# A change to a kernel

A Trainium2 kernel in raw Bass. Each change is traced through the code before it is run; then its result is given, and at the end why.

## The inputs

The reference program's inputs, by name, type and shape:

~~~text
x: float32 [8, 96, 64, 64]
L0_conv_in_proj_w: float32 [384, 96]
L0_conv_conv_w: float32 [192, 1, 4]
L0_conv_conv_b: float32 [192]
L0_conv_x_proj_w: float32 [38, 192]
L0_conv_dt_proj_w: float32 [192, 6]
L0_conv_dt_proj_b: float32 [192]
L0_conv_A_log: float32 [192, 16]
L0_conv_D: float32 [192]
L0_conv_out_proj_w: float32 [96, 192]
L0_conv_ln_gamma: float32 [96]
L0_conv_ln_beta: float32 [96]
L1_attn_Wqkv: float32 [96, 288]
L1_attn_bqkv: float32 [288]
L1_attn_Wff: float32 [96, 96]
L1_attn_bff: float32 [96]
L1_ffn_W1: float32 [384, 96]
L1_ffn_b1: float32 [384]
L1_ffn_W2: float32 [96, 384]
L1_ffn_b2: float32 [96]
~~~

## The kernel

This version passes the check below. Parts that the changes do not touch are left out, as marked.

~~~python
import numpy as np
import concourse.bass as bass
from concourse import mybir
from contextlib import ExitStack
B, C, L = 8, 96, 4096
INNER, STATE, TAPS, RANK = 192, 16, 4, 6
HEADS, HIDDEN = 6, 384
T = 512
CH = L // T
HALO = TAPS - 1
S = T + 1
LOW = 128
HIGH = INNER - LOW
NSUB = 4
QUADS = 6
QUAD = 4
BLOCKS = QUADS * QUAD
LEAD = 2
ROW = C * L // 128
GT = ROW // CH
FIRST = 3
ZS = 3
XS = 3
LINEAR = 40.0
H = T // 2
W2 = T + H
SPIN = 256
AHEAD = 2
# ... lines 29 to 34 stand in the diff
NDA = 2
FEED_PE = [("apply", 0), ("up1", 4), ("down", 5), ("var", 2), ("up0", 3), ("up2", 3), ("cen", 1)]
FEED_ACT = [("hc1", 4), ("yc", 5), ("ln", 2), ("rs", 2), ("hc0", 3), ("sq", 1), ("hc2", 3)]
FEED_DVE = [("q8", 3), ("x2", 0), ("hb0", 4), ("hb2", 4), ("hb1", 4), ("h8", 4), ("yb", 5)]
OVER = 1
def build(nc, I, cols, out):
    f32, f16 = mybir.dt.float32, mybir.dt.float16
    fp8 = mybir.dt.float8e5
    ALU = mybir.AluOpType
# ... lines 44 to 46 left out
    with ctx:
# ... lines 48 to 51 left out
        def sem(name):
            return ctx.enter_context(nc.semaphore(name))
        LAST = B * CH - 1
# ... lines 55 to 65 left out
        def place(k):
            return (k if known(k) else k.c) % CH
        def there(k):
            return not known(k) or 0 <= k <= LAST
        def early(k):
            return not known(k) or 0 <= k <= LAST - CH
        def leading(k):
            return 0 < k < CH + 1
        def inside(k):
# ... lines 75 to 80 stand in the diff
            return k * per + more if known(k) else k.first[per] + (k.c * per + more)
        def kept(k):
            return count(k, 16, 16 * (CH + 2) + 16)
        class Progress:
            def __init__(self, name, per=1, exists=there):
                self.sem, self.per, self.exists = sem(name), per, exists
            def at(self, k, n=None):
                return count(k, self.per, LEAD * self.per + (self.per if n is None else n))
        class ByBatch(Progress):
            def at(self, k, n=None):
                return batch(k) * self.per + (LEAD * self.per + (self.per if n is None else n))
        class Ahead(Progress):
            def at(self, k):
                return count(k, 1, LEAD + 1 - FIRST * CH)
        R = sb("R", [128, QUADS, QUAD, S])
        flat = R[:, :, :, :].rearrange("p s q t -> p (s q t)")
        gx = [flat[:, n * ROW:(n + 1) * ROW].rearrange("p (k t) -> p k t", t=T) for n in range(FIRST)]
        stage = flat[:, FIRST * ROW:QUADS * QUAD * S]
# ... lines 99 to 113 left out
        wz, cb, dsk, wx, one_row, dtw = (W[n] for n in ("wz_in", "conv_b", "D", "wx", "one_row", "dtw"))
# ... lines 115 to 142 left out
        Bs = sb("Bs", [128, 2, 2, T])
# ... lines 144 to 147 left out
        us = sb("us", [128, QUADS, T])
        D = sb("D", [128, NDBU, QUAD, T + 1])[:, :, :, 0:T]
        bc_d = nc.dram_tensor("bc_d", (2, 2, STATE, T), f32).ap()
        lo_d = nc.dram_tensor("lo_d", (2, 2, 32, QUAD, T), f32).ap()
# ... lines 152 to 176 left out
        Y, PB, G0, G1, G2, G3 = bank("Y"), bank("PB"), bank("G0"), bank("G1"), bank("G2"), bank("G3")
# ... lines 178 to 180 left out
        gx_in = [sem("gx_in0"), sem("gx_in1"), sem("gx_in2"), sem("gx_in3")]
        g_stats = sem("g_stats")
        s_in = sem("s_in")
        passed = sem("passed")
        x_in, xq_in = sem("x_in"), sem("xq_in")
        bc_out, sp_out = sem("bc_out"), [sem("dl_out"), sem("du_out")]
        b_in = [sem("b_in0"), sem("b_in1")]
        c_in = [sem("c_in0"), sem("c_in1")]
# ... lines 189 to 194 stand in the diff
        x1_in, th_in = sem("x1_in"), sem("th_in")
        late_x, late_t = sem("late_x"), sem("late_t")
        normed = Progress("normed")
        gset = ByBatch("gset")
        gn_mean, gn_dev = Ahead("gn_mean"), Ahead("gn_dev")
        gn_aggr, gn_mm, gn_act = ByBatch("gn_aggr"), ByBatch("gn_mm", 2), ByBatch("gn_act", 6, later)
        front_mm = Progress("front_mm", 4)
        front_ev = Progress("front_ev", 4)
        silued = Progress("silued", 2)
        back_mm = Progress("back_mm", 3)
        st_done = Progress("st_done")
        sp_done = Progress("sp_done", 3)
        dl_done, du_done = Progress("dl_done"), Progress("du_done")
        exp_done = Progress("exp_done", BLOCKS)
        b_put = Progress("b_put", 3)
        dbu_d, dbu_p = Progress("dbu_d", 3), Progress("dbu_p", 3)
        scanned = Progress("scanned", BLOCKS)
        hc_done = Progress("hc_done", QUADS)
        summed = Progress("summed", QUADS)
        skipped = Progress("skipped")
        gated = Progress("gated", 2)
        post_mm = Progress("post_mm", 6)
        post_act = Progress("post_act", 5)
        post_ln = Progress("post_ln", 2)
        post_dve = Progress("post_dve", 4)
        fold_mm, fold_ev = ByBatch("fold_mm", 4), ByBatch("fold_ev", 4, early)
        f_apply, last_tokens = sem("f_apply"), sem("last_tokens")
        f_x2, f_cen, f_sq, f_var = (Progress(n, 1, inside) for n in ("f_x2", "f_cen", "f_sq", "f_var"))
        f_ln, f_rs, f_q8 = (Progress(n, 1, inside) for n in ("f_ln", "f_rs", "f_q8"))
        f_up, f_h16, f_hb, f_h8 = (
# ... lines 225 to 233 stand in the diff
            for s in sems:
                eng.sem_inc(s.sem, LEAD * s.per)
        block = ctx.enter_context(nc.Block())
        def own_wait(eng):
            eng.sem_inc(passed, 1)
        EXP_LN, SILU = "natural_log_exp_and_others", "silu_and_others"
        PERS = (1, 2, 3, 4, 5, 6, 16, BLOCKS, 32)
        def iterations(eng, iteration, begin=-AHEAD, end=LAST + 1 + ON):
            for g in range(begin, end):
                iteration(g)
        def freed(progress, k, n=None):
            if not progress.exists(k):
# ... lines 246 to 251 stand in the diff
            for s in range(len(ks) + max(lag for _, lag in order)):
                for name, lag in order:
                    if 0 <= s - lag < len(ks):
                        steps[name](ks[s - lag])
        LEFT = list(range(LAST + 1 - CH - OVER, LAST + 1))
        LATE_CEN, LATE_VAR, LATE_UP, LATE_APPLY, LATE_DOWN = (G0, G1), G2, (DA[0], DA[1], Y), PB, G3
        def x1_of(m):
            if known(m) and m == LAST:
                return x1[:, :]
            return xt[:, m % XS, :] if early(m) else tx[:, place(m), :]
        def tokens_of(m):
            if known(m) and m == LAST:
# ... lines 264 to 269 left out
        def low(buf, s):
            return buf[:, 0:QUAD, :]
        def high(buf):
            return buf[:, QUAD:QUADS, :].unsqueeze(1).to_broadcast([128, 2, 2, T])
        def shaped(quad, s):
            return quad if s in LOWS else quad.rearrange("p (w i) t -> p w i t", i=2)
        def of_states(buf, s):
            if s in LOWS:
                h, w = LOWS[s]
                return buf[:, h, w, :].unsqueeze(1).to_broadcast([128, QUAD, T])
            return buf[:, HIGHS[s], :, :].unsqueeze(2).to_broadcast([128, 2, 2, T])
# ... lines 281 to 283 left out
        def _(sp_eng):
# ... lines 285 to 307 left out
            def load_stats(k):
                sp_eng.wait_ge(gn_dev.sem, gn_dev.at(k - 1))
# ... lines 310 to 312 left out
            def keep_x1(k):
                if not known(k) or k < LAST:
                    sp_eng.wait_ge(post_dve.sem, post_dve.at(k, 2))
# ... lines 316 to 318 left out
            def keep_th(k):
                if not known(k) or k < LAST:
                    sp_eng.wait_ge(post_dve.sem, post_dve.at(k, 3))
# ... lines 322 to 324 left out
            def spill_bc(k):
                sp_eng.wait_ge(st_done.sem, st_done.at(k))
                if there(k - 2):
                    for n in range(2):
                        sp_eng.wait_ge(b_in[n], count(k - 2, 16, 16))
                        sp_eng.wait_ge(c_in[n], count(k - 2, 16, 16))
# ... lines 331 to 336 left out
            def spill(k, w):
                done, src, spread_in = ((dl_done, dl, d_in), (du_done, du, u_in))[w]
                p = place(k) % 2
                sp_eng.wait_ge(done.sem, done.at(k))
                if there(k - 2):
                    for n in range(2):
                        sp_eng.wait_ge(spread_in[n], count(k - 2, 16, 16))
                sp_eng.dma_start(lo_d[p, w].rearrange("e i t -> (e i) t"), src[:, part(0)]).then_inc(sp_out[w], 16)
                spill_high(p, w, src)
            def first_spills():
# ... lines 347 to 349 left out
                for w, done, src in ((0, dl_done, dl), (1, du_done, du)):
                    sp_eng.wait_ge(done.sem, done.at(0))
                    sp_eng.sem_inc(sp_out[w], 16)
                    spill_high(0, w, src)
            def copies(src, n):
                return src.rearrange("e i t -> e (i t)").unsqueeze(1).to_broadcast([32, NSUB, n * T])
            def spread(k, w, n, dst, landed):
# ... lines 357 to 359 left out
                else:
                    sp_eng.wait_ge(sp_out[w], count(k, 48, 48))
                if n == 0:
                    sp_eng.dma_start(dst[:, 0:QUAD, :], copies(lo_d[p, w], QUAD)).then_inc(landed[0], 16)
                else:
                    sp_eng.dma_start(dst[:, QUAD:QUADS, :], copies(hi_d[p, w], 2)).then_inc(landed[1], 16)
            def spread_delta(k, n):
                sp_eng.wait_ge(exp_done.sem, exp_done.at(k - 1, (4, 6)[n] * QUAD))
                spread(k, 0, n, ds, d_in)
            def spread_du(k, n):
                if n == 0:
                    sp_eng.wait_ge(dbu_d.sem, dbu_d.at(k - 1))
                sp_eng.wait_ge(dbu_p.sem, dbu_p.at(k - 1, 1 + 2 * n))
                spread(k, 1, n, us, u_in)
# ... lines 374 to 376 left out
            def load_b(k, n):
                sp_eng.wait_ge(bc_out, count(k, 16, 16))
                sp_eng.wait_ge(dbu_d.sem, dbu_d.at(k - 1, 2 + n))
                sp_eng.wait_ge(dbu_p.sem, dbu_p.at(k - 1, 2 + n))
                sp_eng.dma_start(Bs[:, n, :, :].rearrange("p w t -> p (w t)"),
                                 states(place(k) % 2, 0, n)).then_inc(b_in[n], 16)
            def load_c(k, n):
                sp_eng.wait_ge(bc_out, count(k, 16, 16))
# ... lines 385 to 400 left out
            def store(m):
                sp_eng.wait_ge(f_out.sem, f_out.at(m))
# ... lines 403 to 405 left out
            def load_late():
                sp_eng.wait_ge(summed.sem, summed.at(LAST))
                sp_eng.wait_ge(x1_out, kept(LAST - 1))
                sp_eng.wait_ge(th_out, kept(LAST - 1))
# ... lines 410 to 413 left out
            def iteration(g):
# ... lines 415 to 461 left out
                if known(g) and g == LAST + 1:
                    load_late()
            iterations(sp_eng, iteration)
            for m in LEFT[OVER:]:
                sp_eng.wait_ge(f_out.sem, f_out.at(m))
                t = place(m) * T
                sp_eng.dma_start(out[batch(m), :, t:t + T], x1_of(m)).then_inc(o_out, 16)
            sp_eng.wait_ge(o_out, kept(LAST))
        @block.gpsimd
        def _(pool):
            credit(nc.gpsimd, by_pool)
            def first_delta_u():
                pool.wait_ge(dl_low, 1)
                pool.wait_ge(silued.sem, silued.at(0, 1))
                nc.gpsimd.tensor_tensor(du[:, part(0)], dl[:, part(0)], u[:, 0, part(0)], ALU.mult).then_inc(du_low, 1)
                pool.wait_ge(dl_done.sem, dl_done.at(0))
                nc.gpsimd.tensor_tensor(du[:, part(1)], dl[:, part(1)], u[:, 0, part(1)], ALU.mult).then_inc(du_done.sem, 1)
            def delta_u(k):
# ... lines 480 to 482 left out
                    pool.wait_ge(low_out[1], 16)
                pool.wait_ge(dl_done.sem, dl_done.at(k))
                pool.wait_ge(silued.sem, silued.at(k, 1))
                if there(k - 1):
                    pool.wait_ge(sp_out[1], count(k - 1, 48, 48))
                nc.gpsimd.tensor_tensor(du[:, :], dl[:, :], u[:, place(k) % 2, :], ALU.mult)\
                    .then_inc(du_done.sem, 1)
            def inputs(k, s, done=dbu_p.sem):
# ... lines 491 to 496 stand in the diff
                pool.wait_ge(scanned.sem, scanned.at(k, QUAD * (s + 1)))
                pool.wait_ge(c_in[pair(s)], count(k, 16, 16))
                nc.gpsimd.tensor_tensor(shaped(R[:, s, :, 0:T], s), shaped(R[:, s, :, 1:S], s), of_states(Cs, s),
                                        ALU.mult).then_inc(hc_done.sem, 1)
            def iteration(g):
                if there(g - 1):
                    product(g - 1, 5)
                if there(g):
# ... lines 505 to 518 left out
            def late_result(m):
                pool.wait_ge(f_yb.sem, f_yb.at(m))
                pool.wait_ge(f_x2.sem, f_x2.at(m))
                nc.gpsimd.tensor_tensor(x1_of(m), y16[:, :], x1_of(m), ALU.add).then_inc(f_out.sem, 1)
# ... lines 523 to 525 left out
        def _(act):
            credit(nc.scalar, by_act)
# ... lines 528 to 534 left out
            def chunk_mean(k):
                act.wait_ge(s_in, count(k, 16, 16 - 16 * FIRST * CH))
                if place(k) == 0:
                    act.wait_ge(gn_aggr.sem, gn_aggr.at(k - CH))
                i, j = place(k) // 2, 3 * (place(k) % 2)
                nc.scalar.activation(xg[:, :], xg[:, :], ACT.Identity, scale=1.0 / GT,
                                     accum_out=bsa[:, i, j + 1:j + 2]).then_inc(gn_mean.sem, 1)
            def chunk_dev(k):
                act.wait_ge(gn_mean.sem, gn_mean.at(k))
                i, j = place(k) // 2, 3 * (place(k) % 2)
                nc.scalar.activation(xg[:, :], xg[:, :], ACT.Square, scale=-1.0 * GT, bias=bsa[:, i, j + 1:j + 2],
                                     accum_out=bsa[:, i, j + 2:j + 3]).then_inc(gn_dev.sem, 1)
            def group_square(k, src, n):
                if n == 1:
                    act.wait_ge(gn_mm.sem, gn_mm.at(k, 1))
                    nc.scalar.activation(gt[:, 0:1], src[:, 0:1], ACT.Square).then_inc(gn_act.sem, 1)
                else:
                    act.wait_ge(gn_act.sem, gn_act.at(k, 1))
                    nc.scalar.activation(gt[:, 1:2], gt[:, 0:1], ACT.Identity,
                                         bias=mv[:, batch(k) % FIRST, 1:2]).then_inc(gn_act.sem, 1)
                    nc.scalar.activation(gt[0:C, 2:3], src[0:C, 1:2], ACT.Identity,
                                         scale=-1.0).then_inc(gn_act.sem, 1)
            def group_scale(k, src, n):
                if n == 1:
                    act.wait_ge(gn_mm.sem, gn_mm.at(k, 2))
                    nc.scalar.activation(gt[0:C, 3:4], src[0:C, 0:1], ACT.Ln,
                                         bias=epsn[0:C, :]).then_inc(gn_act.sem, 1)
                elif n == 2:
                    act.wait_ge(gn_act.sem, gn_act.at(k, 4))
                    nc.scalar.activation(gsc[:, :], gt[0:C, 3:4], ACT.Exp, scale=-0.5).then_inc(gn_act.sem, 1)
                else:
                    act.wait_ge(gn_act.sem, gn_act.at(k, 5))
                    nc.scalar.activation(gsh[:, :], gt[0:C, 2:3], ACT.Identity,
                                         scale=gsc[:, :]).then_inc(gn_act.sem, 1)
            for n in range(1, 3):
                group_square(0, G0, n)
            for n in range(1, 4):
                group_scale(0, G1, n)
            def set_batch(k):
                act.wait_ge(gn_act.sem, gn_act.at(k))
                nc.scalar.copy(cgs[:, 0:1], gsc[:, :])
                nc.scalar.copy(cgs[:, 1:2], gsh[:, :]).then_inc(gset.sem, 1)
                act.wait_ge(gset.sem, gset.at(k))
            def norm(k):
                if place(k) == 0:
                    set_batch(k)
                act.wait_ge(x_in, count(k, 16, 16))
                lo = HALO if place(k) == 0 else 0
                if lo:
                    act.wait_ge(front_mm.sem, front_mm.at(k - 1))
                    nc.scalar.copy(un[:, 0:HALO], zero[0:C, 0:HALO])
                nc.scalar.activation(un[:, lo:], un[:, lo:], ACT.Identity, bias=cgs[:, 1:2],
                                     scale=cgs[:, 0:1]).then_inc(normed.sem, 1)
            def front_evac(k, n, src):
                evac(k, n, src, n + 1)
            def evac(k, n, src, after):
                act.wait_ge(front_mm.sem, front_mm.at(k, after))
                if n == 0:
                    act.wait_ge(silued.sem, silued.at(k - 1, 1 if k == 1 else None))
                if n in (0, 3):
                    v = n // 3
                    nc.scalar.activation(raw[:, 0, part(v)], src[:, 0:T - H * v], ACT.Identity,
                                         bias=cb[:, v:v + 1]).then_inc(front_ev.sem, 1)
                else:
                    v = n - 1
                    nc.scalar.copy(raw[:, 1, part(v)], src[:, 0:T - H * v]).then_inc(front_ev.sem, 1)
            def silu_u(k, after=None):
                act.wait_ge(front_ev.sem, front_ev.at(k, after))
                act.wait_ge(skipped.sem, skipped.at(k - 2))
                act.wait_ge(du_done.sem, du_done.at(k - 2))
                nc.scalar.activation(u[:, place(k) % 2, :], raw[:, 0, :], ACT.Silu).then_inc(silued.sem, 1)
            def silu(k):
                silu_u(k)
                if there(k - ZS):
                    act.wait_ge(gated.sem, gated.at(k - ZS))
                nc.scalar.activation(z[:, k % ZS, :], raw[:, 1, :], ACT.Silu).then_inc(silued.sem, 1)
                nc.scalar.preload_act_table_set(EXP_LN)
            def state_rows(k, src):
                act.wait_ge(back_mm.sem, back_mm.at(k, 1))
                act.wait_ge(back_mm.sem, back_mm.at(k - 1))
                if there(k - 1):
                    act.wait_ge(bc_out, count(k - 1, 16, 16))
                nc.scalar.activation(st[:, :], src[:, :], ACT.Identity, bias=one_row).then_inc(st_done.sem, 1)
            def parts(k, v, src):
                act.wait_ge(back_mm.sem, back_mm.at(k, 2 + v))
                act.wait_ge(du_done.sem, du_done.at(k - 1))
                if there(k - 1):
                    act.wait_ge(sp_out[0], count(k - 1, 48, 48))
                if k == 1:
                    act.wait_ge(low_out[0], 16)
                nc.scalar.activation(dl[:, part(v)], src[:, 0:T - H * v], ACT.Exp).then_inc(sp_done.sem, 1)
            def softplus(k):
                act.wait_ge(sp_done.sem, sp_done.at(k, 2))
                nc.scalar.activation(dl[:, :], dl[:, :], ACT.Ln, bias=1.0).then_inc(sp_done.sem, 1)
            def put_b(k, s):
                if k == 0 and s == 1:
                    return
                h, w = LOWS[s]
# ... lines 633 to 640 stand in the diff
                    act.wait_ge(d_in[0 if s in LOWS else 1], count(k, 16, 16))
                act.wait_ge(scanned.sem, scanned.at(k, j + 1 - NDA))
                i = q if s in LOWS else QUAD + q % 2
                nc.scalar.activation(DA[j % NDA][:, :], ds[:, i, :], ACT.Exp,
                                     scale=A[:, j:j + 1]).then_inc(exp_done.sem, 1)
            def square(k, n, src):
                act.wait_ge(post_mm.sem, post_mm.at(k, 1 + 2 * n))
                act.wait_ge(post_mm.sem, post_mm.at(k, 2) if n else post_mm.at(k - 1, 4))
                nc.scalar.activation(sq[:, :], src[0:C, :], ACT.Square).then_inc(post_act.sem, 1)
            def inv_ln(k, n, src):
                act.wait_ge(post_mm.sem, post_mm.at(k, 2 + 2 * n))
                act.wait_ge(post_dve.sem, post_dve.at(k, 1) if n else post_dve.at(k - 1, 3))
                nc.scalar.activation(rs[:, :], src[0:C, :], ACT.Ln, bias=epsn[0:C, :]).then_inc(post_ln.sem, 1)
            def inv_std(k, n):
                act.wait_ge(post_ln.sem, post_ln.at(k, n + 1))
                nc.scalar.activation(rs[:, :], rs[:, :], ACT.Exp, scale=-0.5).then_inc(post_act.sem, 1)
            def token_copy(k, src):
                act.wait_ge(post_mm.sem, post_mm.at(k, 5))
                act.wait_ge(post_mm.sem, post_mm.at(k - 1, 6))
                nc.scalar.copy(tT[:, :, 0:C], src[:, 0:4 * C].rearrange("p (a c) -> p a c", c=C))\
                    .then_inc(post_act.sem, 1)
# ... lines 662 to 665 left out
            def inv_ln_x2(m, src):
                act.wait_ge(f_var.sem, f_var.at(m))
                act.wait_ge(f_q8.sem, f_q8.at(m - 1))
# ... lines 669 to 672 left out
            def hidden(m, n, src):
                act.wait_ge(f_up.sem, f_up.at(m, n + 1))
                act.wait_ge(f_h8.sem, f_h8.at(m - 1))
                nc.scalar.copy(h16[:, n, :], src[:, :]).then_inc(f_h16.sem, 1)
# ... lines 677 to 684 left out
                nc.scalar.activation(h8[:, :, :], h16[:, :, :], ACT.Relu, saturate=False).then_inc(f_h8.sem, 1)
            def output(m, src):
                act.wait_ge(f_down.sem, f_down.at(m))
                act.wait_ge(f_out.sem, f_out.at(m - 1))
                nc.scalar.copy(y16[:, :], src[0:C, :]).then_inc(f_y16.sem, 1)
            def output_bias(m):
                act.wait_ge(f_y16.sem, f_y16.at(m))
                nc.scalar.activation(y16[:, :], y16[:, :], ACT.Identity, bias=b2q[:, :]).then_inc(f_yb.sem, 1)
# ... lines 693 to 708 stand in the diff
                    group_square(g + 3, PB, 1)
                    group_square(g + 3, PB, 2)
                decay(g, 1, 3)
# ... lines 712 to 719 stand in the diff
                    group_scale(g + 3, PB, 3)
                put_b(g, 3)
                decay(g, 2, 2)
                square(g - 1, 0, G1)
                decay(g, 2, 3)
                norm(g + 2)
                inv_ln(g - 1, 0, G3)
                inv_std(g - 1, 0)
# ... lines 728 to 736 left out
                front_evac(g + 2, 0, G3)
                decay(g, 4, 1)
                front_evac(g + 2, 1, G1)
# ... lines 740 to 742 left out
                front_evac(g + 2, 2, G3)
# ... lines 744 to 750 left out
            def iteration(g):
                if leading(g):
# ... lines 753 to 756 left out
                if there(g + 1) and g > 0:
                    front_evac(g + 1, 3, G1)
# ... lines 759 to 772 left out
                if place(g + 3) == 0 and later(g + 3):
                    group_square(g + 3, PB, 1)
                if there(g):
                    decay(g, 1, 2)
                if place(g + 3) == 0 and later(g + 3):
                    group_square(g + 3, PB, 2)
                if there(g):
                    decay(g, 1, 3)
                if inside(g - 11):
                    output(g - 11, G1)
# ... lines 783 to 791 left out
                if place(g + 3) == 0 and later(g + 3):
                    group_scale(g + 3, PB, 1)
                if there(g):
                    decay(g, 2, 2)
                if there(g - 1):
                    square(g - 1, 0, G1)
# ... lines 798 to 807 left out
                if place(g + 3) == 0 and later(g + 3):
                    group_scale(g + 3, PB, 2)
# ... lines 810 to 813 left out
                if place(g + 3) == 0 and later(g + 3):
                    group_scale(g + 3, PB, 3)
# ... lines 816 to 823 left out
                if there(g + 2):
                    front_evac(g + 2, 0, G3)
# ... lines 826 to 832 left out
                if there(g + 2):
                    front_evac(g + 2, 1, G1)
# ... lines 835 to 838 left out
                if there(g + 2):
                    front_evac(g + 2, 2, G3)
# ... lines 841 to 870 left out
            def ending():
                k, m = LAST, LEFT[0] - 1
# ... lines 873 to 875 left out
                output(m - 1, G1)
# ... lines 877 to 882 left out
                inv_ln(k, 1, G1)
# ... lines 884 to 894 left out
            def beginning():
                nc.scalar.copy(un[:, 0:HALO], zero[0:C, 0:HALO])
                act.wait_ge(x_in, 16)
                act.wait_ge(gn_act.sem, gn_act.at(0))
                nc.scalar.activation(un[:, HALO:], un[:, HALO:], ACT.Identity, bias=gsh[:, :],
                                     scale=gsc[:, :]).then_inc(normed.sem, 1)
                nc.scalar.preload_act_table_set(SILU)
                set_batch(0)
                for v, src in enumerate((G3, G1)):
                    act.wait_ge(front_mm.sem, front_mm.at(0, 1 + v))
                    last = nc.scalar.activation(u[:, 0, part(v)], src[:, 0:T - H * v], ACT.Silu, bias=cb[:, v:v + 1])
                    if v == 0:
                        last.then_inc(front_ev.sem, 2)
                    else:
                        last.then_inc(silued.sem, 1)
# ... lines 910 to 912 left out
                for v in range(2):
                    act.wait_ge(front_mm.sem, front_mm.at(0, 3 + v))
                    nc.scalar.copy(z[:, 0, part(v)], DA[v][:, 0:T - H * v]).then_inc(front_ev.sem, 1)
                norm(1)
                parts(0, 0, G3)
                act.wait_ge(sp_done.sem, sp_done.at(0, 1))
                nc.scalar.activation(dl[:, part(0)], dl[:, part(0)], ACT.Ln, bias=1.0).then_inc(soft_low, 1)
                parts(0, 1, G0)
                act.wait_ge(sp_done.sem, sp_done.at(0, 2))
                nc.scalar.activation(dl[:, part(1)], dl[:, part(1)], ACT.Ln, bias=1.0).then_inc(sp_done.sem, 1)
# ... lines 923 to 926 left out
                act.wait_ge(front_ev.sem, front_ev.at(0))
                nc.scalar.activation(z[:, 0, :], z[:, 0, :], ACT.Silu).then_inc(silued.sem, 1)
                evac(1, 3, G1, 4)
# ... lines 930 to 934 left out
            iterations(act, iteration, 0, LAST + 1)
# ... lines 936 to 941 left out
        def _(dve):
# ... lines 943 to 947 left out
            def stats(n, parts):
                per = ROW // T // len(parts)
                if n:
                    dve.wait_ge(gn_aggr.sem, gn_aggr.at(CH * n - CH))
# ... lines 952 to 957 left out
                nc.vector.bn_aggr(mv[:, n, :], bst[:, :, :]).then_inc(gn_aggr.sem, 1)
# ... lines 959 to 964 left out
            credit(nc.vector, by_dve)
# ... lines 966 to 968 left out
            for t in range(TAPS):
                step(nc.vector.tensor_tensor(wcv[:, t, :], wxm, cwb[:, t, :], ALU.mult))
# ... lines 971 to 973 left out
            for v in range(2):
                step(nc.vector.tensor_scalar(wd[:, v, :], wd[:, v, :], dsk[:, v:v + 1], None, ALU.mult))
            step(nc.vector.tensor_scalar(wom[:, :], wom[:, :], 1.0 / C, None, ALU.mult))
            for v in range(3):
                step(nc.vector.tensor_scalar(wo[:, v, :], wo[:, v, :], wom[:, v:v + 1], None, ALU.subtract))
            step(nc.vector.tensor_scalar(w1q[:, :], w1f, 1.0, None, ALU.mult, saturate=False))
            step(nc.vector.tensor_scalar(w2q[:, :, :], w2f, 1.0, None, ALU.mult, saturate=False))
            step(nc.vector.tensor_scalar(b1h[:, :], b1f, 1.0, None, ALU.mult, saturate=False))
            step(nc.vector.tensor_scalar(b2h[:, :], b2f, 1.0, None, ALU.mult, saturate=False))
# ... lines 983 to 986 left out
            wf = PB[0:C + 1, 0:2 * C].rearrange("p (v c) -> p v c", c=C)
# ... lines 988 to 990 left out
            def aggregate(k):
                if known(k) and k < FIRST * CH:
                    return
                dve.wait_ge(gn_dev.sem, gn_dev.at(k + CH - 1))
                dve.wait_ge(gn_act.sem, gn_act.at(k - CH))
                own_wait(nc.vector)
                nc.vector.bn_aggr(mv[:, batch(k) % FIRST, :], bsa[:, :, :]).then_inc(gn_aggr.sem, 1)
            def inputs(k, s):
                dve.wait_ge(scanned.sem, scanned.at(k, QUAD * (s + 1 - NDBU)))
                if k == 0 and s == 1:
                    return
                dve.wait_ge(b_put.sem, b_put.at(k, BY_DVE[s]))
                dve.wait_ge(u_in[0], count(k, 16, 16))
# ... lines 1004 to 1009 stand in the diff
                if q == 0:
                    if k == 0 and s == 1:
                        dve.wait_ge(first_quad, 1)
                    elif s in BY_DVE:
                        dve.wait_ge(dbu_d.sem, dbu_d.at(k, BY_DVE[s]))
# ... lines 1015 to 1020 stand in the diff
            def delta(k, *src):
                for v in range(2):
                    if v or k:
                        dve.wait_ge(sp_done.sem, sp_done.at(k))
                    else:
                        dve.wait_ge(soft_low, 1)
                    last = nc.vector.scalar_tensor_tensor(out=dl[:, part(v)], in0=dl[:, part(v)],
                                                          scalar=LINEAR, in1=src[v][:, 0:T - H * v], op0=ALU.min, op1=ALU.max)
                    if k == 0 and v == 0:
                        last.then_inc(dl_low, 1)
                last.then_inc(dl_done.sem, 1)
                if known(k) and k == 0:
                    stats(2, gx_in[3:4])
            def gate(k, v):
                dve.wait_ge(summed.sem, summed.at(k, 4 + 2 * v))
                dve.wait_ge(post_mm.sem, post_mm.at(k - 1, 1))
                nc.vector.tensor_tensor(yv[:, part(v)], Y[:, 0:T - H * v], z[:, k % ZS, part(v)], ALU.mult).then_inc(gated.sem, 1)
            def scale_out(k, o):
                dve.wait_ge(post_act.sem, post_act.at(k, 2))
                nc.vector.scalar_tensor_tensor(out=o[0:C, :], in0=o[0:C, :], scalar=gam, in1=rs[:, :],
                                               op0=ALU.mult, op1=ALU.mult).then_inc(post_dve.sem, 1)
            def add_x(k, o):
                dve.wait_ge(post_dve.sem, post_dve.at(k, 1))
                dve.wait_ge(xq_in, count(k, 16, 16))
                nc.vector.scalar_tensor_tensor(out=x1[:, :], in0=o[0:C, :], scalar=bet, in1=xq[:, :],
                                               op0=ALU.add, op1=ALU.add).then_inc(post_dve.sem, 1)
            def token_norm(k, o):
                dve.wait_ge(post_act.sem, post_act.at(k, 4))
# ... lines 1049 to 1051 left out
                nc.vector.tensor_tensor(th[0:C, :], o[0:C, :], rs[:, :], ALU.mult).then_inc(post_dve.sem, 1)
            def gram(k, o):
                dve.wait_ge(post_mm.sem, post_mm.at(k, 6))
                dve.wait_ge(post_dve.sem, post_dve.at(k - 1))
                if place(k) == 0:
                    nc.vector.tensor_copy(G[:, :], o[0:C + 1, 0:C + 1]).then_inc(post_dve.sem, 1)
                else:
                    nc.vector.tensor_tensor(G[:, :], o[0:C + 1, 0:C + 1], G[:, :], ALU.add)\
                        .then_inc(post_dve.sem, 1)
            def fold(k, n, o):
                dve.wait_ge(fold_mm.sem, fold_mm.at(k, n))
                both = o[0:C + 1, 0:2 * C].rearrange("p (v c) -> p v c", c=C)
                if n == 1:
                    nc.vector.tensor_copy(ga[:, :], o[0:C + 1, 0:C]).then_inc(fold_ev.sem, 1)
                elif n == 2:
                    nc.vector.tensor_tensor(gk[:, :], o[0:C, 0:C], mask, ALU.mult).then_inc(fold_ev.sem, 1)
                elif n == 3:
                    nc.vector.tensor_copy(gp[0:C, :, :], both[0:C]).then_inc(fold_ev.sem, 1)
                else:
                    if there(k - CH - 1):
                        dve.wait_ge(f_x2.sem, f_x2.at(k - CH - 1))
                    nc.vector.tensor_copy(MT[:, batch(k) % 2, :, :], both).then_inc(fold_ev.sem, 1)
            def norm_x2(m, o):
# ... lines 1075 to 1077 left out
                nc.vector.tensor_tensor(q8[:, :], o[0:C, :], frs[:, :], ALU.mult, saturate=False).then_inc(f_q8.sem, 1)
            def result(m, o):
                dve.wait_ge(f_x2.sem, f_x2.at(m))
                dve.wait_ge(f_yb.sem, f_yb.at(m))
                nc.vector.tensor_tensor(x1_of(m), o[0:C, :], y16[:, :], ALU.add).then_inc(f_out.sem, 1)
            def iteration(g):
                if place(g + 3) == 0 and later(g + 3):
# ... lines 1085 to 1095 left out
                if place(g - 10) == 0 and early(g - 10):
                    fold(g - 10, 4, G1)
                if there(g):
                    scan(g, 0, 3)
                if inside(g - 12):
                    result(g - 12, G2)
                if there(g - 1):
                    gate(g - 1, 1)
                if there(g):
                    scan(g, 1, 0)
# ... lines 1106 to 1111 stand in the diff
                if there(g):
                    scan(g, 2, 1)
                if there(g + 1):
                    delta(g + 1, G3, G0)
                if there(g):
                    scan(g, 2, 2)
                    inputs(g, 3)
                    scan(g, 2, 3)
                if there(g - 1):
                    scale_out(g - 1, G1)
                if there(g):
                    scan(g, 3, 0)
                if there(g - 1):
                    add_x(g - 1, G1)
# ... lines 1126 to 1151 left out
            def ending():
                k, m = LAST, LEFT[0] - 1
# ... lines 1154 to 1157 left out
                gram(k - 1, PB)
# ... lines 1159 to 1164 left out
                result(m - 1, PB)
                last_copy(DA[1])
                gram(k, G1)
                for n in range(1, 5):
                    fold(LEFT[OVER], n, DA[1])
            def last_copy(src):
                dve.wait_ge(post_mm.sem, post_mm.at(LAST, 5))
                dve.wait_ge(post_mm.sem, post_mm.at(LAST - 1, 6))
                nc.vector.tensor_copy(tT[:, :, 0:C], src[:, 0:4 * C].rearrange("p (a c) -> p a c", c=C))\
                    .then_inc(last_tokens, 1)
            iterations(dve, iteration, end=LAST + 1)
# ... lines 1176 to 1198 left out
        def _(pe):
# ... lines 1200 to 1208 left out
            def group_centre(k, o):
                pe.wait_ge(gn_aggr.sem, gn_aggr.at(k))
# ... lines 1211 to 1213 left out
            def group_var(k, o):
                pe.wait_ge(gn_act.sem, gn_act.at(k, 3))
# ... lines 1216 to 1220 left out
            group_var(0, G1)
            spin(5, Y, *ones)
            pe.wait_ge(gn_act.sem, gn_act.at(0, 4))
            pe.wait_ge(w_conv, 1)
            def conv(k, v, o, taps=range(TAPS)):
                for t in taps:
                    if t == 0:
                        pe.wait_ge(normed.sem, normed.at(k))
# ... lines 1229 to 1243 left out
            def x_proj(k, o):
                pe.wait_ge(silued.sem, silued.at(k, 1))
# ... lines 1246 to 1250 left out
            def dt_proj(k, v, o):
                if k == 0 and v == 0:
                    spin(2, Y, *ones)
                pe.wait_ge(st_done.sem, st_done.at(k))
# ... lines 1255 to 1260 left out
            def sum_states(k, s):
                pe.wait_ge(hc_done.sem, hc_done.at(k, s + 1))
                if s == 0:
                    pe.wait_ge(gated.sem, gated.at(k - 1))
                for q in range(QUAD):
# ... lines 1266 to 1272 left out
            def add_skip(k, v):
                if v:
                    pe.wait_ge(gated.sem, gated.at(k, 1))
# ... lines 1276 to 1281 left out
            def out_proj(k, o):
                pe.wait_ge(gated.sem, gated.at(k))
# ... lines 1284 to 1288 left out
            def variance(k, n, o):
                pe.wait_ge(post_act.sem, post_act.at(k, 3 if n else 1))
                one(o[0:C, :], avg, sq[:, :]).then_inc(post_mm.sem, 1)
            def centre(k, o):
                pe.wait_ge(post_dve.sem, post_dve.at(k, 2))
                one(o[0:C, :], cen, x1[:, :]).then_inc(post_mm.sem, 1)
            def to_tokens(k, o):
                pe.wait_ge(post_dve.sem, post_dve.at(k, 3))
# ... lines 1297 to 1299 left out
            def gram(k, o):
                if k == LAST:
                    pe.wait_ge(last_tokens, 1)
                else:
                    pe.wait_ge(post_act.sem, post_act.at(k, 5))
# ... lines 1305 to 1307 left out
            def fold(k, n, o):
                both = o[0:C + 1, 0:2 * C].rearrange("p (v c) -> p v c", c=C)
                if n == 1:
                    pe.wait_ge(post_dve.sem, post_dve.at(k + CH - 1))
                else:
                    pe.wait_ge(fold_ev.sem, fold_ev.at(k, n - 1))
# ... lines 1314 to 1322 left out
            def landed(m):
# ... lines 1324 to 1326 left out
                elif m < LAST:
# ... lines 1328 to 1330 left out
                else:
                    pe.wait_ge(post_dve.sem, post_dve.at(m, 3))
                    pe.wait_ge(post_mm.sem, post_mm.at(m, 3))
            def centre_x2(m, o):
                if place(m) == 0:
                    pe.wait_ge(fold_ev.sem, fold_ev.at(m))
# ... lines 1337 to 1350 left out
            def up(m, n, o):
                pe.wait_ge(f_q8.sem, f_q8.at(m))
# ... lines 1353 to 1360 left out
            def iteration(g):
# ... lines 1362 to 1366 left out
                if place(g - 10) == 0 and early(g - 10):
                    freed(front_ev, g + 1, 4)
                    fold(g - 10, 4, G1)
                if inside(g - 12):
                    ((place(g - 10) == 0 and freed(fold_ev, g - 10, 3)) or freed(f_h16, g - 11, 3)
                     or freed(post_ln, g - 2, 2) or freed(f_h16, g - 11, 1) or freed(f_q8, g - 11)
                     or freed(post_dve, g - 3, 4) or freed(post_act, g - 3, 5) or freed(f_out, g - 13))
# ... lines 1374 to 1376 left out
                if there(g + 1):
                    (freed(post_dve, g - 2, 3) or (place(g - 10) == 0 and freed(fold_ev, g - 10, 1))
                     or freed(f_ln, g - 11) or freed(dl_done, g))
                    x_proj(g + 1, G0)
                if there(g - 2):
                    (freed(f_out, g - 12) or (place(g - 10) == 0 and freed(fold_ev, g - 10, 3))
                     or freed(f_h16, g - 11, 3) or freed(post_ln, g - 2, 2))
                    to_tokens(g - 2, G2)
                if place(g + 3) == 0 and later(g + 3):
                    pe.wait_ge(dbu_d.sem, dbu_d.at(g, BY_DVE[1]))
                    group_centre(g + 3, PB)
                if there(g + 1):
                    (freed(f_h16, g - 11, 2)
                     or freed(front_ev, g + 1, 3))
                    dt_proj(g + 1, 0, G3)
                if inside(g - 11):
                    ((place(g - 10) == 0 and freed(fold_ev, g - 10, 4)) or freed(front_ev, g + 1, 4)
                     or freed(front_ev, g + 1, 2)
                     or freed(post_dve, g - 2, 2) or freed(f_y16, g - 12))
                    down(g - 11, G1)
                if there(g + 1):
                    freed(st_done, g + 1)
                    dt_proj(g + 1, 1, G0)
                if there(g - 2):
                    freed(post_act, g - 2, 5)
                    gram(g - 2, G2)
                if place(g + 3) == 0 and later(g + 3):
                    group_var(g + 3, PB)
                if there(g - 1):
                    (freed(f_y16, g - 11) or (place(g - 10) == 0 and freed(fold_ev, g - 10, 4))
                     or freed(front_ev, g + 1, 4))
                    out_proj(g - 1, G1)
                if inside(g - 10):
                    freed(post_dve, g - 2, 4)
                    centre_x2(g - 10, G2)
                if there(g - 1):
                    (freed(dl_done, g + 1)
                     or freed(f_h16, g - 11, 2))
                    variance(g - 1, 0, G3)
                if inside(g - 10):
                    freed(dl_done, g + 1) or freed(st_done, g + 1) or freed(post_dve, g - 2, 3)
                    variance_x2(g - 10, G0)
                if there(g + 2):
                    freed(post_ln, g - 1, 1) or freed(dl_done, g + 1)
                    conv(g + 2, 0, G3)
                if place(g - 9) == 0 and early(g - 9):
                    freed(f_ln, g - 10) or freed(dl_done, g + 1)
# ... lines 1424 to 1426 left out
                if there(g + 2):
                    (freed(post_dve, g - 1, 2) or freed(f_y16, g - 11)
                     or (place(g - 10) == 0 and freed(fold_ev, g - 10, 4)) or freed(front_ev, g + 1, 4))
                    z_proj(g + 2, 0, G1)
                if place(g - 9) == 0 and early(g - 9):
                    freed(front_ev, g + 2, 1)
                    fold(g - 9, 2, G3)
                if there(g - 1):
                    ((place(g - 9) == 0 and freed(fold_ev, g - 9, 1)) or freed(f_ln, g - 10)
                     or freed(dl_done, g + 1))
                    centre(g - 1, G0)
                if there(g + 2):
                    (place(g - 9) == 0 and freed(fold_ev, g - 9, 2)) or freed(front_ev, g + 2, 1)
                    z_proj(g + 2, 1, G3)
                if inside(g - 10):
                    freed(f_q8, g - 10)
# ... lines 1443 to 1445 left out
                if inside(g - 10):
                    (freed(front_ev, g + 2, 3) or (place(g - 9) == 0 and freed(fold_ev, g - 9, 2))
                     or freed(front_ev, g + 2, 1) or freed(post_ln, g - 1, 1) or freed(dl_done, g + 1)
                     or freed(f_h16, g - 11, 2))
                    up(g - 10, 1, G3)
                if there(g - 1):
                    freed(f_h16, g - 10, 1) or freed(f_q8, g - 10) or freed(post_dve, g - 2, 4)
                    variance(g - 1, 1, G2)
                if there(g + 2):
                    freed(front_ev, g + 2, 2)
                    conv(g + 2, 1, G1, (0, 1))
# ... lines 1457 to 1467 left out
                if there(g + 2):
                    conv(g + 2, 1, G1, (2, 3))
            def ending():
                k, m = LAST, LEFT[0] - 1
# ... lines 1472 to 1477 left out
                gram(k - 1, PB)
                out_proj(k, DA[0])
                pe.wait_ge(post_dve.sem, post_dve.at(k - 1, 2))
                down(m - 1, G1)
                pe.wait_ge(f_h16.sem, f_h16.at(m - 1, 2))
                variance(k, 0, G3)
                pe.wait_ge(f_out.sem, f_out.at(m - 2))
                centre_x2(m, G2)
                pe.wait_ge(post_dve.sem, post_dve.at(k - 1))
                x2_tokens(m - 1, PB)
                centre(k, DA[1])
                pe.wait_ge(post_act.sem, post_act.at(k - 1, 5))
                variance_x2(m, G0)
                pe.wait_ge(f_y16.sem, f_y16.at(m - 1))
                variance(k, 1, G1)
                x2_x1(m - 1, PB)
# ... lines 1494 to 1501 left out
                gram(k, G1)
                x2_x1(m, Y)
                for n in range(1, 5):
                    fold(LEFT[OVER], n, DA[1])
                    if n < 4:
                        spin(1, G1, *weights)
                down(m, G3)
            def beginning():
                conv(0, 0, G3)
                conv(0, 1, G1)
# ... lines 1512 to 1515 left out
                pe.wait_ge(front_ev.sem, front_ev.at(0, 1))
                dt_proj(0, 0, G3)
                dt_proj(0, 1, G0)
                one(PB[0:C + 1, 0:2 * C].rearrange("p (v c) -> p v c", c=C), wfT, idcen).then_inc(w_fold, 1)
                conv(1, 0, G2)
                pe.wait_ge(front_ev.sem, front_ev.at(0))
                z_proj(1, 0, DA[0])
                z_proj(1, 1, DA[1])
                conv(1, 1, G1)
            beginning()
            iterations(pe, iteration, 0, LAST + 1)
# ... lines 1527 to 1533 left out
            def late_centre(m):
                pe.wait_ge(f_x2.sem, f_x2.at(m))
                pe.wait_ge(f_q8.sem, f_q8.at(m - 2))
# ... lines 1537 to 1546 left out
            pe.wait_ge(fold_ev.sem, fold_ev.at(LAST))
# ... lines 1548 to 1550 left out
def kernel(x, L0_conv_in_proj_w, L0_conv_conv_w, L0_conv_conv_b, L0_conv_x_proj_w, L0_conv_dt_proj_w,
# ... lines 1552 to 1567 left out
    for s in range(QUADS):
        for q in range(QUAD):
# ... lines 1570 to 1607 left out
    kept = {
        "off_group": consts["off_group"], "of_group": consts["of_group"], "A_log": np.asarray(L0_conv_A_log)[chans, states],
        "conv_b": cols_of(np.asarray(L0_conv_conv_b)[chan], 2), "wz_in": win[:, INNER + ychan],
        "wx": wx, "one_row": consts["one_row"], "dtw": dtw, "D": cols_of(np.asarray(L0_conv_D)[chan], 2),
# ... lines 1612 to 1624 left out
    def side_by_side(tensors):
        width = sum(int(np.prod(np.shape(a)[1:])) for a in tensors.values())
        whole, where, at = np.zeros((128, width), np.float32), {}, 0
# ... lines 1628 to 1648 left out
~~~

## The check

Each version is built for the chip and then run in the instruction-level simulator with its race detector on. The run must end, and the outputs must be finite and agree with the reference within bounds. A version can fail by a data race, a semaphore race, a deadlock, NaN or inf, wrong values, a read of memory that it has not written, or a refusal by the build. The simulator fills memory that was never written with NaN and refuses most reads of bytes that still belong to an earlier tile.

## Change 1, to the kernel above

~~~diff
--- before.py
+++ after.py
@@ -29,6 +29,7 @@
 ON = 5
 LOWS = {0: (0, 0), 1: (0, 1), 2: (1, 0), 3: (1, 1)}
 HIGHS = {4: 0, 5: 1}
+SHARE = 128
 BY_DVE = {0: 1, 1: 2, 3: 3}
 BY_POOL = {2: 1, 4: 2, 5: 3}
 NDBU = 3
@@ -75,6 +76,8 @@
             return 0 <= k <= LAST - CH - OVER
         def later(k):
             return not known(k) or CH <= k <= LAST
+        def shares(k):
+            return leading(k) and not (place(k + 3) == 0 and later(k + 3))
         def ahead(k):
             return not known(k) or FIRST * CH <= k <= LAST
         def count(k, per, more=0):
@@ -189,6 +192,7 @@
         d_in = [sem("d_in0"), sem("d_in1")]
         u_in = [sem("u_in0"), sem("u_in1")]
         first_quad = sem("first_quad")
+        end_b, end_d = Progress("end_b"), Progress("end_d")
         soft_low, dl_low, du_low = sem("soft_low"), sem("dl_low"), sem("du_low")
         low_out = [sem("dl_low_out"), sem("du_low_out")]
         o_out, x1_out, th_out = sem("o_out"), sem("x1_out"), sem("th_out")
@@ -225,9 +229,9 @@
             Progress("f_up", 3, inside), Progress("f_h16", 3, inside), Progress("f_hb", 3, inside),
             Progress("f_h8", 1, inside))
         f_down, f_y16, f_yb, f_out = (Progress(n, 1, inside) for n in ("f_down", "f_y16", "f_yb", "f_out"))
-        by_act = [normed, gset, gn_mean, gn_dev, gn_act, front_ev, silued, st_done, sp_done, b_put, exp_done, post_act,
+        by_act = [end_b, normed, gset, gn_mean, gn_dev, gn_act, front_ev, silued, st_done, sp_done, b_put, exp_done, post_act,
                   post_ln, f_sq, f_ln, f_rs, f_h16, f_hb, f_h8, f_y16, f_yb]
-        by_dve = [gn_aggr, dl_done, dbu_d, scanned, gated, post_dve, f_q8, f_out, fold_ev]
+        by_dve = [end_d, gn_aggr, dl_done, dbu_d, scanned, gated, post_dve, f_q8, f_out, fold_ev]
         by_pe = [gn_mm, front_mm, back_mm, summed, skipped, post_mm, fold_mm, f_x2, f_cen, f_var, f_up, f_down]
         by_pool = [du_done, dbu_p, hc_done]
         def credit(eng, sems):
@@ -246,6 +250,11 @@
                 return False
             nc.tensor.wait_ge(progress.sem, progress.at(k, n))
             return True
+        def seen(k):
+            n = 1
+            while k + n <= LAST and not shares(k + n):
+                n += 1
+            return n
         def steps_to(k, s):
             return 2 if known(k) and k == 0 and s == 3 else 1
         def skewed(ks, steps, order):
@@ -491,6 +500,10 @@
                 pool.wait_ge(scanned.sem, scanned.at(k, QUAD * (s + 1 - NDBU)))
                 pool.wait_ge(b_in[pair(s)], count(k, 16, 16))
                 pool.wait_ge(u_in[0 if s in LOWS else 1], count(k, 16, 16))
+                if s == 2 and shares(k):
+                    nc.gpsimd.tensor_tensor(D[:, 2, :, 0:T - SHARE], us[:, 0:QUAD, 0:T - SHARE],
+                                            Bs[:, 1, 0, 0:T - SHARE].unsqueeze(1).to_broadcast([128, QUAD, T - SHARE]), ALU.mult).then_inc(done, 1)
+                    return
                 nc.gpsimd.tensor_tensor(shaped(D[:, s % NDBU, :, :], s), low(us, s) if s in LOWS else high(us),
                                         of_states(Bs, s), ALU.mult).then_inc(done, 1)
             def product(k, s):
@@ -633,8 +646,14 @@
                 if s == 3 and place(k + 3) == 0 and later(k + 3):
                     act.wait_ge(gn_act.sem, gn_act.at(k + 3, 4))
                 act.wait_ge(b_in[h], count(k, 16, 16))
+                if s == 3 and shares(k):
+                    act.wait_ge(end_d.sem, end_d.at(k))
                 act.wait_ge(dbu_d.sem, dbu_d.at(k, BY_DVE[s] - steps_to(k, s)))
                 nc.scalar.copy(PB[:, :], Bs[:, h, w, :]).then_inc(b_put.sem, steps_to(k, s))
+            def put_end_b(k):
+                act.wait_ge(b_in[1], count(k, 16, 16))
+                act.wait_ge(dbu_d.sem, dbu_d.at(k, BY_DVE[1] - (1 if k == 0 else 0)))
+                nc.scalar.copy(PB[:, T - SHARE:], Bs[:, 1, 0, T - SHARE:]).then_inc(end_b.sem, seen(k))
             def decay(k, s, q):
                 j = QUAD * s + q
                 if q == 0:
@@ -693,16 +712,18 @@
             def leading_iteration(g):
                 put_b(g, 1)
                 decay(g, 0, 1)
-                front_evac(g + 1, 3, G1)
                 if there(g - 2):
                     inv_std(g - 2, 1)
                 decay(g, 0, 2)
+                front_evac(g + 1, 3, G1)
                 decay(g, 0, 3)
                 silu(g + 1)
                 decay(g, 1, 0)
                 decay(g, 1, 1)
+                decay(g, 1, 2)
+                if shares(g):
+                    put_end_b(g)
                 state_rows(g + 1, G0)
-                decay(g, 1, 2)
                 if there(g - 2):
                     token_copy(g - 2, G2)
                 if place(g + 3) == 0 and later(g + 3):
@@ -712,8 +733,8 @@
                 parts(g + 1, 0, G3)
                 decay(g, 2, 0)
                 parts(g + 1, 1, G0)
+                decay(g, 2, 1)
                 softplus(g + 1)
-                decay(g, 2, 1)
                 if place(g + 3) == 0 and later(g + 3):
                     group_scale(g + 3, PB, 1)
                     group_scale(g + 3, PB, 2)
@@ -1004,6 +1025,12 @@
                 nc.vector.tensor_tensor(D[:, s % NDBU, :, :], low(us, s),
                                         PB[:, :].unsqueeze(1).to_broadcast([128, QUAD, T]), ALU.mult)\
                     .then_inc(dbu_d.sem, steps_to(k, s))
+            def last_inputs(k):
+                dve.wait_ge(scanned.sem, scanned.at(k - 1))
+                dve.wait_ge(end_b.sem, end_b.at(k))
+                dve.wait_ge(u_in[0], count(k, 16, 16))
+                nc.vector.tensor_tensor(D[:, 2, :, T - SHARE:], us[:, 0:QUAD, T - SHARE:],
+                                        PB[:, T - SHARE:].unsqueeze(1).to_broadcast([128, QUAD, SHARE]), ALU.mult).then_inc(end_d.sem, seen(k))
             def scan(k, s, q):
                 j = QUAD * s + q
                 dve.wait_ge(exp_done.sem, exp_done.at(k, j + 1))
@@ -1015,6 +1042,8 @@
                     else:
                         dve.wait_ge(dbu_p.sem, dbu_p.at(k, BY_POOL[s]))
                     dve.wait_ge(summed.sem, summed.at(k - 1, s + 1))
+                if s == 2 and q == 0 and shares(k):
+                    dve.wait_ge(end_d.sem, end_d.at(k))
                 before = 0.0 if place(k) == 0 else R[:, s, q, T:S]
                 nc.vector.tensor_tensor_scan(R[:, s, q, 1:S], DA[j % NDA][:, :], D[:, s % NDBU, q, :], before,
                                              ALU.mult, ALU.add).then_inc(scanned.sem, 1)
@@ -1106,6 +1135,8 @@
                     scan(g, 1, 1)
                     scan(g, 1, 2)
                     scan(g, 1, 3)
+                    if shares(g):
+                        last_inputs(g)
                     scan(g, 2, 0)
                 if there(g - 2):
                     gram(g - 2, G2)
~~~

### Trace

1. The hunks, in order.
 - `SHARE = 128`: the column count of the shared tail.
 - `shares(k)`: a new predicate built on `leading` and `later`.
 - `end_b`, `end_d`: two new `Progress` semaphores with per 1.
 - `by_act` and `by_dve`: `end_b` and `end_d` join the credited lists.
 - `seen(k)`: the size of the new increments.
 - Pool `inputs`: for s == 2 on a sharing chunk it writes only `D[:, 2, :, 0:384]`, from `us` and `Bs[:, 1, 0, 0:384]`.
 - ACT `put_b`: for s == 3 it gains a wait on `end_d`. `put_end_b` copies `Bs[:, 1, 0, 384:]` to `PB[:, 384:]` and increments `end_b`.
 - ACT `leading_iteration`: `front_evac(g + 1, 3, G1)`, `state_rows` and `softplus` move later, and `put_end_b` is called.
 - DVE `last_inputs`: reads PB and `us`, writes `D[:, 2, :, 384:]`, increments `end_d`.
 - DVE `scan`: waits on `end_d` at s 2, q 0. `iteration` calls `last_inputs(g)` before `scan(g, 2, 0)`.

2. Which chunks share? `leading(k)` is `0 < k < CH + 1`, with CH = 4096 / 512 = 8, so k = 1..8. The exclusion is `place(k + 3) == 0 and later(k + 3)`: k = 5 gives k + 3 = 8, place 0, and `CH <= 8 <= 63` holds. Shared chunks are therefore 1, 2, 3, 4, 6, 7, 8. Chunk 0 does not share. All g come from a Python `range`, so they are plain integers.

3. Values of `seen`. LAST = 8 * 8 - 1 = 63.
 - `seen(1)`: `shares(2)` is true, so the loop does not run and it returns 1. The same holds for k = 2 and 3.
 - `seen(4)`: `shares(5)` is false, n becomes 2, `shares(6)` is true; returns 2.
 - `seen(6)` = `seen(7)` = 1.
 - `seen(8)`: chunks 9 to 63 do not share; n stops at 56.
 The function makes up for chunks that are skipped after a shared one. Nothing in it looks back to chunk 0.

4. Does D slot 2 have a clean handover? s = 2 gives `s % NDBU` = 2, the slot that both new writes name. The tail write waits `scanned.at(k - 1)`, all 24 blocks of the previous chunk, which includes s = 5, the last user of slot 2. The Pool write waits `scanned.at(k, QUAD * (2 + 1 - 3))` = `scanned.at(k, 0)`, the same point. Columns 0:384 and 384:512 are disjoint and together cover T. Closed.

5. Are the operands legal? Pool reads `us` and `Bs` and writes `D`, all SBUF. The PB copy is made by ACT and PB is read by DVE. The Trainium skill (PSUM) bars only GpSimd and DMA from PSUM and allows a DVE instruction one PSUM tensor input; `last_inputs` has exactly one, PB, next to `us`. Closed.

6. Is PB free when `put_end_b` writes it? It waits `dbu_d.at(k, BY_DVE[1])` = `dbu_d.at(k, 2)`, so the DVE product that read PB for s = 1 is complete. The next PB write, `put_b(k, 3)`, waits `end_d.at(k)`, after the tail read. In the one leading chunk where group work uses PB, k = 5, sharing is off. The ordering is sound, provided the counts can be reached.

7. Can the counts be reached? `Progress.at` returns `count(k, self.per, LEAD * self.per + self.per)` and `count` returns `k * per + more` for a known k. With per 1 and LEAD 2, `at(0)` = 3, `at(1)` = 4, `at(2)` = 5. `credit` does `eng.sem_inc(s.sem, LEAD * s.per)`, so each starts at 2. The scheme expects chunk 0 to add one. For comparison, `st_done` holds 2 after the credit, 3 after chunk 0, 4 after chunk 1, which matches `at(1)` = 4.

8. What adds the chunk 0 step to `end_b`? Its only printed increment is `.then_inc(end_b.sem, seen(k))` in `put_end_b`, called under `if shares(g)` in `leading_iteration`. Iteration 0 does not take that path, since `leading(0)` is false. The branch `1 if k == 0 else 0` inside `put_end_b` is never used. The semaphore is introduced by this diff, and no hunk of it adds another increment. After `put_end_b(1)` the value is 2 + 1 = 3.

9. DVE at g = 1. After `scan(g, 1, 3)`, `last_inputs(1)` issues `dve.wait_ge(end_b.sem, end_b.at(k))`, a wait for 4. The value is 3. The fourth count can only come from `put_end_b(2)`. That sits in ACT iteration 2, behind `decay(1, 2, 2)` in iteration 1, which waits `scanned.at(1, 10 + 1 - 2)` = nine blocks of chunk 1. DVE has completed eight, since `scan(1, 2, 0)` comes after `last_inputs(1)` on its in-order queue. Neither side can move.

10. Does `end_d` offer a way out? It too stands at 2, and its only increment is the product inside `last_inputs`, which is blocked. Even if that product ran, the value would be 3 while `scan(1, 2, 0)` and `put_b(1, 3)` want `end_d.at(1)` = 4. The same missing step is present twice. For later chunks: `end_b` would be 3, 4, 5, 7 after chunks 1 to 4 where `at(4)` = 7 only needs chunk 0's step to be present; 2 + 1 + 1 + 1 + 2 = 7 is reached one early increment too far ahead only through `seen(4)` = 2, which does not help chunk 1.

11. Moved ACT lines. `decay(1, 0, 2)` waits for one scanned block of chunk 1 and now precedes `front_evac(2, 3, G1)`. Some PE lines that use G1 are left out, so that reorder cannot be fully closed; the stall in step 9 does not depend on it. If the reorder stalled instead, the result would again be a hang.

12. Weighing. Slot 2 of D and the PB reuse are guarded. The counting is off by one from the first shared chunk, because chunk 0 contributes nothing to `end_b` or `end_d`. This is met on every schedule in iteration 1, before any output is finished, with DVE waiting for 4 against 3 and ACT waiting for DVE. The forecast is a deadlock.

Verdict before the run: it deadlocks (chance of passing: 3 in 100).

### Result

The version deadlocked.

~~~text
DeadlockException: Deadlock detected!
simulate(): machine quiescent with 5 timeline(s) still parked — deadlock:
  Core 0: DVE waits for ACT, ACT waits for DVE.
  Core 0: DVE is stuck at I-16528 (EventSemaphore, just before kernel.py:1032): end_b (Sem130) is 3 and must be >= 4. ACT I-7050 (TensorCopy, kernel.py:656) would add 1, but comes 54 instructions after I-6959, where ACT is stuck; 5 more instructions would add to it.
  Core 0: ACT is stuck at I-6959 (EventSemaphore, just before kernel.py:652): end_d (Sem131) is 2 and must be >= 4. DVE I-16529 (TensorTensor, kernel.py:1032) would add 1, but comes 1 instruction after I-16528, where DVE is stuck; 6 more instructions would add to it.
  Core 0: PL is stuck at I-4571 (EventSemaphore, just before kernel.py:497): dl_done (Sem157) is 4 and must be >= 5. DVE I-16540 (TensorScalarPtr, kernel.py:1056) would add 1, but comes 7 instructions after I-16528, where DVE is stuck; 61 more instructions would add to it.
  Core 0: PE is stuck at I-23284 (EventSemaphore, just before kernel.py:1234): dl_done (Sem157) is 4 and must be >= 5. DVE I-16540 (TensorScalarPtr, kernel.py:1056) would add 1, but comes 7 instructions after I-16528, where DVE is stuck; 61 more instructions would add to it.
  Core 0: SP is stuck at I-162 (EventSemaphore, just before kernel.py:353): dl_done (Sem157) is 4 and must be >= 5. DVE I-16540 (TensorScalarPtr, kernel.py:1056) would add 1, but comes 7 instructions after I-16528, where DVE is stuck; 61 more instructions would add to it.
~~~

## Trying a fix

Steps 8 to 10 found it: chunk 0 adds nothing. DVE waits for `end_b` at 4 against 3. ACT stops in `put_b(1, 3)`, ahead of step 9's `decay(1, 2, 2)`, for `end_d` at 4 against 2. `seen` feeds both semaphores, so chunk 1 must add 2 there.

~~~diff
--- before.py
+++ after.py
@@ -255,5 +255,5 @@
             while k + n <= LAST and not shares(k + n):
                 n += 1
-            return n
+            return n + 1 if k == 1 else n
         def steps_to(k, s):
             return 2 if known(k) and k == 0 and s == 3 else 1
~~~

After chunks 1, 2, 3, 4, 6, 7 and 8 both semaphores hold 4, 5, 6, 8, 9, 10 and 66. Each wait is met by its own chunk's increment and not before it, and 66 equals `at(63)`. The next increments follow the waits through `dbu_d` or `end_b`. The new risk is what the stall hid: the moved `front_evac`, `state_rows` and `softplus`, whose G1 and load orders rest partly on left-out lines. That risk looks smaller than the gain. Chance of passing: 87 in 100.

The patched version passed the check.

The run confirms that one extra count at chunk 1, through `seen`, ends the stall in the simulator; the patched version was not run on a chip. It cures the fault, adds no wait and gives up no part of the change. The moved ACT lines passed with the rest, so no run tested them alone. `k == 1` is fixed by hand: another first sharing chunk in `shares` would need it changed.

## Why change 1 failed

The rule comes from the code. For a `Progress` semaphore with per 1, `at(k)` is k + 3. `credit` supplies 2, so chunks 0 to k must together supply k + 1, whether or not each of them shares. Before the change Pool wrote the whole s = 2 product, and `scan(k, 2, 0)`, its consumer, waited for it on `dbu_p`, which every chunk increments.

A chip would hang too: the wait values are unsatisfiable, which the Trainium skill on debugging hangs lists as a usual cause (not run).

The trace in hindsight. Steps 7 to 9 decided it, with step 10 for `end_d`, and the message confirms their counts.

Step 10 is false in "`at(4)` = 7 only needs chunk 0's step to be present": 2 + 1 + 1 + 1 + 2 = 7 already meets it without that step.

Step 9 is incomplete about ACT. `put_end_b(2)` is behind `decay(1, 2, 2)`, which does need nine blocks, but `put_b(1, 3)` comes earlier and is where ACT stops; step 10 did note its wait for 4.

Step 11 rested on left-out PE lines. The patched version keeps the ACT reorder and passes, so in the simulator the reorder causes no stall.

To carry over. When a new progress semaphore is incremented only for some chunks, compare its starting credit plus actual increments with each wait, the first one included, counting the chunks skipped before the first participating one as well as those between and after.
